# First raw-engine version of the sampled-softmax loss: row gathers, log-count correction, PSUM slot pipeline and final log-sum-exp

A Trainium2 kernel in raw Bass, reviewed for correctness before it was run.

## The reference

~~~python
import numpy as np
import jax
import jax.numpy as jnp
def _softmax(x, axis=-1):
    return jax.nn.softmax(x, axis=axis)
def _gelu(x):
    return jax.nn.gelu(x, approximate=True)
def _silu(x):
    return jax.nn.silu(x)
def _sigmoid(x):
    return jax.nn.sigmoid(x)
def _layernorm(x, axis=-1, eps=1e-05):
    m = jnp.mean(x, axis=axis, keepdims=True)
    v = jnp.var(x, axis=axis, keepdims=True)
    return (x - m) / jnp.sqrt(v + eps)
def _scatter_add(tgt, idx, src, axis=0):
    return tgt.at[idx].add(src)
def _segment_sum(src, seg, n):
    return jax.ops.segment_sum(src, seg, n)
kernel_name = 'mk_rec_standalone_d1_rec_r8_748985'
def setup_inputs(seed: int=0):
    np.random.seed(seed)
    _w = jnp.asarray
    def _rec_inputs():
        import jax
        import jax.numpy as jnp
        _rk = jax.random.key(seed)
        r_movie_id = jax.random.randint(jax.random.fold_in(_rk, 1), (2048, 1), 145, 999883, jnp.int32)
        r_target_movie_id = jax.random.randint(jax.random.fold_in(_rk, 2), (2048, 1), 238, 999973, jnp.int32)
        return (r_movie_id, r_target_movie_id)
    r_movie_id, r_target_movie_id = _rec_inputs()
    def _L0_rec_setup():
        import jax, jax.numpy as jnp
        import numpy as np
        VOCAB = 125000
        EMBED = 64
        BATCH = 1024
        NUM_SAMPLED = 1024
        NEG_INF = -1000000000.0
        def _log_uniform_expected_count(ids, num_sampled, range_max):
            idsf = ids.astype(jnp.float32)
            p = (jnp.log(idsf + 2.0) - jnp.log(idsf + 1.0)) / jnp.log(float(range_max) + 1.0)
            return -jnp.expm1(num_sampled * jnp.log1p(-p))
        key = jax.random.key(seed)
        k1, k2, k3, k4, k5, k6 = jax.random.split(key, 6)
        movie_id = jax.random.randint(k1, (BATCH, 1), 0, VOCAB, dtype=jnp.int32)
        target_movie_id = jax.random.randint(k2, (BATCH, 1), 0, VOCAB, dtype=jnp.int32)
        sampled_ids = jax.random.randint(k3, (NUM_SAMPLED,), 0, VOCAB, dtype=jnp.int32)
        front_emb = jax.random.normal(k4, (VOCAB, EMBED), dtype=jnp.float32) * 0.05
        after_emb = jax.random.normal(k5, (VOCAB, EMBED), dtype=jnp.float32) * 0.05
        after_bias = jax.random.normal(k6, (VOCAB,), dtype=jnp.float32) * 0.05
        return {'movie_id': movie_id, 'target_movie_id': target_movie_id, 'sampled_ids': sampled_ids, 'front_emb': front_emb, 'after_emb': after_emb, 'after_bias': after_bias}
    _L0_rec_all = _L0_rec_setup()
    _L0_rec_in = {k: v for k, v in _L0_rec_all.items() if k in ('sampled_ids', 'front_emb', 'after_emb', 'after_bias')}
    del _L0_rec_all
    return {'r_movie_id': r_movie_id, 'r_target_movie_id': r_target_movie_id, 'L0_rec_sampled_ids': _L0_rec_in['sampled_ids'], 'L0_rec_front_emb': _L0_rec_in['front_emb'], 'L0_rec_after_emb': _L0_rec_in['after_emb'], 'L0_rec_after_bias': _L0_rec_in['after_bias']}
def reference(r_movie_id, r_target_movie_id, L0_rec_sampled_ids, L0_rec_front_emb, L0_rec_after_emb, L0_rec_after_bias):
    import jax
    import jax.numpy as jnp
    def _L0_rec_ref(movie_id, target_movie_id, sampled_ids, front_emb, after_emb, after_bias):
        import jax, jax.numpy as jnp
        import numpy as np
        VOCAB = 125000
        EMBED = 64
        BATCH = 1024
        NUM_SAMPLED = 1024
        NEG_INF = -1000000000.0
        def _log_uniform_expected_count(ids, num_sampled, range_max):
            idsf = ids.astype(jnp.float32)
            p = (jnp.log(idsf + 2.0) - jnp.log(idsf + 1.0)) / jnp.log(float(range_max) + 1.0)
            return -jnp.expm1(num_sampled * jnp.log1p(-p))
        inputs = front_emb[movie_id[:, 0]]
        labels = target_movie_id[:, 0]
        true_w = after_emb[labels]
        true_b = after_bias[labels]
        samp_w = after_emb[sampled_ids]
        samp_b = after_bias[sampled_ids]
        true_logits = jnp.sum(inputs * true_w, axis=-1) + true_b
        sampled_logits = jnp.einsum('bd,sd->bs', inputs, samp_w) + samp_b
        true_logits = true_logits - jnp.log(_log_uniform_expected_count(labels, NUM_SAMPLED, VOCAB))
        sampled_logits = sampled_logits - jnp.log(_log_uniform_expected_count(sampled_ids, NUM_SAMPLED, VOCAB))[None, :]
        hits = sampled_ids[None, :] == labels[:, None]
        sampled_logits = jnp.where(hits, sampled_logits + NEG_INF, sampled_logits)
        logits = jnp.concatenate([true_logits[:, None], sampled_logits], axis=1)
        loss = jax.nn.logsumexp(logits, axis=1) - logits[:, 0]
        return loss
    y = _L0_rec_ref(r_movie_id, r_target_movie_id, L0_rec_sampled_ids, L0_rec_front_emb, L0_rec_after_emb, L0_rec_after_bias)
    return y
_drawn_inputs = setup_inputs
def setup_inputs(seed=0):
    import zlib
    import numpy as np
    out = dict(_drawn_inputs(seed))
    spreads = {}
    factors = {'L0_rec_front_emb': 8.0, 'L0_rec_after_emb': 8.0, 'L0_rec_after_bias': 7.005}
    for name, (base, spread) in spreads.items():
        noise = np.random.default_rng([zlib.crc32(name.encode()), seed]).standard_normal(out[name].shape)
        drawn = base * np.exp(spread * noise) if base else spread * noise
        out[name] = jnp.asarray(drawn.astype(out[name].dtype))
    for name, factor in factors.items():
        out[name] = (out[name] * factor).astype(out[name].dtype)
    return out
~~~

## The kernel

A first version; none has passed the check yet.

The kernel computes the sampled-softmax loss for 2048 examples against 1024 shared samples. Bias and log expected count are folded into a 65th embedding column, so one fp32 matmul yields the corrected sampled logits. VectorE rebuilds the logarithm step by step so that the rounding of log(id+2) − log(id+1) follows the reference. Sixteen batch tiles pass through four two-bank PSUM slots: TensorE transposes and multiplies, VectorE masks hits and takes the row maximum, and ScalarE exponentiates with a row sum. The true logit is merged at the end for all tiles at once.

~~~python
import math
import numpy as np
import concourse.bass as bass
from concourse import mybir
from concourse.alu_op_type import AluOpType as ALU
from contextlib import ExitStack
P = 128
VOCAB = 125000
EMBED = 64
AUG = EMBED + 1
SAMPLES = 1024
BATCH = 2048
SAMPLE_TILES = SAMPLES // P
TILES = BATCH // P
NEG_INF = -1e9
SLOTS = 4
GROUP = 4
BANK = 512
CORR = SAMPLE_TILES + TILES
SQRT_HALF = 0.70710677
LOG_P = (0.070376836, -0.1151461, 0.116769984)
LOG_Q = (-0.12420141, 0.14249323, -0.16668057)
LOG_R = (0.20000714, -0.24999994, 0.3333333)
LN2_LOW, LN2_HIGH = -0.00021219444, 0.6933594
def log_uniform_loss(nc, ids, sample_row, front, after, out):
    f32, i32 = mybir.dt.float32, mybir.dt.int32
    ACT = mybir.ActivationFunctionType
    AX = mybir.AxisListType
    ctx = ExitStack()
    with ctx:
        def sb(name, shape, dt=f32):
            return ctx.enter_context(nc.sbuf_tensor(name, shape, dt))
        def sem(name):
            return ctx.enter_context(nc.semaphore(name))
        LAB = SAMPLE_TILES
        MOV = SAMPLE_TILES + TILES
        COLS = MOV + TILES
        id_cols = sb("id_cols", [P, COLS], i32)
        wrap = sb("wrap", [P, COLS])
        wrapped = sb("wrapped", [P, COLS])
        rows = sb("rows", [P, COLS], i32)
        label = sb("label", [P, TILES])
        neg_label = sb("neg_label", [P, TILES])
        sample_ids = sb("sample_ids", [P, SAMPLES], i32)
        ident = sb("ident", [P, P])
        neg_inf = sb("neg_inf", [P, 1])
        ln_big = sb("ln_big", [P, 1])
        w_rows = sb("w_rows", [P, SAMPLE_TILES, AUG])
        x_rows = sb("x_rows", [P, TILES, AUG])
        t_rows = sb("t_rows", [P, TILES, AUG])
        wT = sb("wT", [AUG, SAMPLES])
        xT = sb("xT", [AUG, 2, P])
        masks = sb("masks", [P, TILES, SAMPLES])
        prod = sb("prod", [P, TILES, AUG])
        x12 = sb("x12", [P, 2 * CORR])
        expo = sb("expo", [P, 2 * CORR], i32)
        mant_i = sb("mant_i", [P, 2 * CORR], i32)
        small = sb("small", [P, 2 * CORR])
        expf = sb("expf", [P, 2 * CORR])
        mk = sb("mk", [P, 2 * CORR])
        r = sb("r", [P, 2 * CORR])
        r2 = sb("r2", [P, 2 * CORR])
        r3 = sb("r3", [P, 2 * CORR])
        pa = sb("pa", [P, 2 * CORR])
        pq = sb("pq", [P, 2 * CORR])
        pr = sb("pr", [P, 2 * CORR])
        half = sb("half", [P, 2 * CORR])
        logs = sb("logs", [P, 2 * CORR])
        diff = sb("diff", [P, CORR])
        tt = sb("tt", [P, CORR])
        ser = sb("ser", [P, CORR])
        et = sb("et", [P, CORR])
        quot = sb("quot", [P, CORR])
        sel = sb("sel", [P, CORR], i32)
        neg_id = sb("neg_id", [P, CORR])
        log_count = sb("log_count", [P, CORR])
        row_max = sb("row_max", [P, 2, TILES])
        neg_max = sb("neg_max", [P, TILES])
        sums = sb("sums", [P, TILES])
        dots = sb("dots", [P, TILES])
        top = sb("top", [P, TILES])
        shifted = sb("shifted", [P, 2, TILES])
        weights = sb("weights", [P, 2, TILES])
        total = sb("total", [P, TILES])
        log_total = sb("log_total", [P, TILES])
        loss = sb("loss", [P, TILES])
        logits = ctx.enter_context(nc.psum_tensor("logits", [P, SLOTS, SAMPLES], f32))
        ids_in = sem("ids_in")
        row_in = sem("row_in")
        rows_ok = sem("rows_ok")
        consts_ok = sem("consts_ok")
        ident_step = sem("ident_step")
        ident_ok = sem("ident_ok")
        labels_ok = sem("labels_ok")
        w_in = sem("w_in")
        x_in = [sem(f"x_in{k}") for k in range(GROUP)]
        t_in = [sem(f"t_in{k}") for k in range(GROUP)]
        step = sem("step")
        t_ready = sem("t_ready")
        et_ok = sem("et_ok")
        quot_ok = sem("quot_ok")
        log_count_ok = sem("log_count_ok")
        w_ok = sem("w_ok")
        w_turned = sem("w_turned")
        wT_ok = sem("wT_ok")
        x_turned = sem("x_turned")
        x_copied = sem("x_copied")
        logits_ok = sem("logits_ok")
        act_mask = sem("act_mask")
        act_square = sem("act_square")
        dve_mask = sem("dve_mask")
        max_ok = sem("max_ok")
        neg_ok = sem("neg_ok")
        exp_ok = sem("exp_ok")
        dot_ok = sem("dot_ok")
        shifted_ok = sem("shifted_ok")
        weights_ok = sem("weights_ok")
        total_ok = sem("total_ok")
        log_ok = sem("log_ok")
        loss_ok = sem("loss_ok")
        out_ok = sem("out_ok")
        on_act = lambda t: t % 4 < 2
        act_masks = [t for t in range(TILES) if on_act(t)]
        dve_masks = [t for t in range(TILES) if not on_act(t)]
        block = ctx.enter_context(nc.Block())
        @block.sync
        def _(sp):
            sp.dma_start(id_cols[:, :], ids).then_inc(ids_in, 16)
            sp.dma_start(sample_ids[:, :], sample_row.rearrange("(a n) -> a n", a=1).to_broadcast([P, SAMPLES])).then_inc(row_in, 16)
            sp.wait_ge(loss_ok, 1)
            sp.dma_start(out.rearrange("(p t) -> p t", t=TILES), loss[:, :]).then_inc(out_ok, 16)
            sp.wait_ge(out_ok, 16)
        @block.gpsimd
        def _(pool):
            pool.memset(ident[:, :], 0.0).then_inc(ident_step, 1)
            pool.memset(x_rows[:, :, EMBED], 1.0).then_inc(consts_ok, 1)
            pool.wait_ge(ident_step, 1)
            pool.affine_select(out=ident[:, :], in_=ident[:, :], compare_op=ALU.not_equal, fill=1.0,
                               base=0, pattern=[[-1, P]], channel_multiplier=1).then_inc(ident_ok, 1)
            def gather(dst, table, col):
                return pool.indirect_dma_start(dst, None, table,
                                               bass.IndirectOffsetOnAxis(ap=rows[:, col:col + 1], axis=0))
            pool.wait_ge(rows_ok, 1)
            for j in range(SAMPLE_TILES):
                gather(w_rows[:, j, :], after, j).then_inc(w_in, 16)
            for t in range(TILES):
                g, k = divmod(t, GROUP)
                if g:
                    pool.wait_ge(x_in[k], 16 * g)
                    pool.wait_ge(t_in[k], 16 * g)
                gather(x_rows[:, t, 0:EMBED], front, MOV + t).then_inc(x_in[k], 16)
                gather(t_rows[:, t, :], after, LAB + t).then_inc(t_in[k], 16)
        @block.tensor
        def _(pe):
            pe.wait_ge(ident_ok, 1)
            pe.wait_ge(consts_ok, 1)
            def turn_x(t):
                g, k = divmod(t, GROUP)
                pe.wait_ge(x_in[k], 16 * (g + 1))
                if t >= SLOTS:
                    pe.wait_ge(exp_ok, t - SLOTS + 1)
                nc.tensor.transpose(logits[0:AUG, t % SLOTS, 0:P], x_rows[:, t, :], ident[:, :]).then_inc(x_turned, 1)
            pe.wait_ge(w_ok, 1)
            for j in range(SAMPLE_TILES):
                m = nc.tensor.transpose(logits[0:AUG, SLOTS - 1, j * P:(j + 1) * P], w_rows[:, j, :], ident[:, :])
                if j % 4 == 3:
                    m.then_inc(w_turned, 1)
            turn_x(0)
            pe.wait_ge(wT_ok, 2)
            for t in range(TILES):
                if t + 1 < TILES:
                    turn_x(t + 1)
                pe.wait_ge(x_copied, t + 1)
                for h in range(2):
                    m = nc.tensor.matmul(logits[:, t % SLOTS, h * BANK:(h + 1) * BANK], xT[:, t % 2, :],
                                         wT[:, h * BANK:(h + 1) * BANK], start=True, stop=True)
                m.then_inc(logits_ok, 1)
        @block.scalar
        def _(act):
            nc.scalar.preload_act_table_set("natural_log_exp_and_others")
            made = [0]
            def square(t):
                nc.scalar.activation(masks[:, t, :], sample_ids[:, :], ACT.Square,
                                     bias=neg_label[:, t:t + 1], scale=1.0).then_inc(act_square, 1)
            def hit(t):
                made[0] += 1
                act.wait_ge(act_square, made[0])
                nc.scalar.activation(masks[:, t, :], masks[:, t, :], ACT.Exp, bias=ln_big[:, 0:1],
                                     scale=-256.0).then_inc(act_mask, 1)
            act.wait_ge(row_in, 16)
            act.wait_ge(labels_ok, 1)
            square(act_masks[0])
            square(act_masks[1])
            hit(act_masks[0])
            act.wait_ge(t_ready, 1)
            nc.scalar.activation(et[:, :], tt[:, :], ACT.Exp, scale=-1.0).then_inc(et_ok, 1)
            hit(act_masks[1])
            square(act_masks[2])
            act.wait_ge(quot_ok, 1)
            nc.scalar.activation(log_count[:, :], quot[:, :], ACT.Ln).then_inc(log_count_ok, 1)
            hit(act_masks[2])
            square(act_masks[3])
            hit(act_masks[3])
            todo = list(act_masks[4:])
            act.wait_ge(w_turned, 1)
            nc.scalar.copy(wT[:, 0:BANK], logits[0:AUG, SLOTS - 1, 0:BANK]).then_inc(wT_ok, 1)
            def copy_x(t):
                act.wait_ge(x_turned, t + 1)
                if t >= 2:
                    act.wait_ge(logits_ok, t - 1)
                nc.scalar.copy(xT[:, t % 2, :], logits[0:AUG, t % SLOTS, 0:P]).then_inc(x_copied, 1)
            copy_x(0)
            for t in range(TILES):
                if t + 1 < TILES:
                    copy_x(t + 1)
                act.wait_ge(max_ok, t + 1)
                nc.scalar.activation(logits[:, t % SLOTS, :], logits[:, t % SLOTS, :], ACT.Exp, bias=neg_max[:, t:t + 1],
                                     accum_out=sums[:, t:t + 1]).then_inc(exp_ok, 1)
                if todo:
                    if t % 2 == 0:
                        square(todo[0])
                    else:
                        hit(todo.pop(0))
            act.wait_ge(shifted_ok, 1)
            nc.scalar.activation(weights[:, :, :], shifted[:, :, :], ACT.Exp).then_inc(weights_ok, 1)
            act.wait_ge(total_ok, 1)
            nc.scalar.activation(log_total[:, :], total[:, :], ACT.Ln).then_inc(log_ok, 1)
        @block.vector
        def _(dve):
            done = [0]
            V = nc.vector
            def link(ins):
                done[0] += 1
                ins.then_inc(step, 1)
                dve.wait_ge(step, done[0])
            dve.wait_ge(ids_in, 16)
            link(V.tensor_scalar(wrap[:, :], id_cols[:, :], 0.0, float(VOCAB), ALU.is_lt, ALU.mult))
            link(V.scalar_tensor_tensor(wrapped[:, :], id_cols[:, :], float(VOCAB - 1), wrap[:, :], ALU.min, ALU.add))
            V.tensor_scalar(rows[:, :], wrapped[:, :], 0.0, None, ALU.max).then_inc(rows_ok, 1)
            V.memset(neg_inf[:, :], -NEG_INF)
            V.memset(ln_big[:, :], math.log(-NEG_INF))
            V.tensor_scalar(label[:, :], id_cols[:, LAB:MOV], 1.0, None, ALU.mult)
            link(V.tensor_scalar(neg_label[:, :], id_cols[:, LAB:MOV], -1.0, None, ALU.mult))
            V.tensor_scalar(neg_id[:, :], id_cols[:, 0:CORR], 0.0, 3e38, ALU.min, ALU.mult).then_inc(labels_ok, 1)
            V.tensor_scalar(x12[:, 0:CORR], id_cols[:, 0:CORR], 1.0, None, ALU.add)
            link(V.tensor_scalar(x12[:, CORR:], id_cols[:, 0:CORR], 2.0, None, ALU.add))
            bits = x12[:, :].bitcast(i32)
            V.tensor_scalar(expo[:, :], bits, 23, None, ALU.logical_shift_right)
            link(V.tensor_scalar(mant_i[:, :], bits, 0x7fffff, 0x3f000000, ALU.bitwise_and, ALU.bitwise_or))
            m = mant_i[:, :].bitcast(f32)
            V.tensor_scalar(small[:, :], m, SQRT_HALF, None, ALU.is_lt)
            link(V.scalar_tensor_tensor(mk[:, :], m, SQRT_HALF, m, ALU.is_lt, ALU.mult))
            V.scalar_tensor_tensor(expf[:, :], expo[:, :], 126.0, small[:, :], ALU.subtract, ALU.subtract)
            link(V.scalar_tensor_tensor(r[:, :], m, 1.0, mk[:, :], ALU.subtract, ALU.add))
            V.tensor_scalar(pa[:, :], r[:, :], LOG_P[0], LOG_P[1], ALU.mult, ALU.add)
            V.tensor_scalar(pq[:, :], r[:, :], LOG_Q[0], LOG_Q[1], ALU.mult, ALU.add)
            V.tensor_scalar(pr[:, :], r[:, :], LOG_R[0], LOG_R[1], ALU.mult, ALU.add)
            link(V.tensor_tensor(r2[:, :], r[:, :], r[:, :], ALU.mult))
            V.tensor_tensor(pa[:, :], pa[:, :], r[:, :], ALU.mult)
            V.tensor_tensor(pq[:, :], pq[:, :], r[:, :], ALU.mult)
            V.tensor_tensor(pr[:, :], pr[:, :], r[:, :], ALU.mult)
            V.scalar_tensor_tensor(half[:, :], r2[:, :], -0.5, r[:, :], ALU.mult, ALU.add)
            link(V.tensor_tensor(r3[:, :], r2[:, :], r[:, :], ALU.mult))
            link(V.scalar_tensor_tensor(pa[:, :], pa[:, :], LOG_P[2], r3[:, :], ALU.add, ALU.mult))
            link(V.scalar_tensor_tensor(pa[:, :], pq[:, :], LOG_Q[2], pa[:, :], ALU.add, ALU.add))
            link(V.tensor_tensor(pa[:, :], pa[:, :], r3[:, :], ALU.mult))
            link(V.scalar_tensor_tensor(pa[:, :], pr[:, :], LOG_R[2], pa[:, :], ALU.add, ALU.add))
            link(V.tensor_tensor(pa[:, :], pa[:, :], r3[:, :], ALU.mult))
            link(V.scalar_tensor_tensor(pa[:, :], expf[:, :], LN2_LOW, pa[:, :], ALU.mult, ALU.add))
            link(V.tensor_tensor(half[:, :], half[:, :], pa[:, :], ALU.add))
            link(V.scalar_tensor_tensor(logs[:, :], expf[:, :], LN2_HIGH, half[:, :], ALU.mult, ALU.add))
            link(V.tensor_tensor(diff[:, :], logs[:, CORR:], logs[:, 0:CORR], ALU.subtract))
            log_range = math.log(VOCAB + 1.0)
            c = [SAMPLES / (n * log_range ** n) for n in range(1, 7)]
            link(V.tensor_scalar(tt[:, :], diff[:, :], c[5], c[4], ALU.mult, ALU.add))
            link(V.tensor_tensor(tt[:, :], tt[:, :], diff[:, :], ALU.mult))
            for n in (3, 2, 1):
                link(V.scalar_tensor_tensor(tt[:, :], tt[:, :], c[n], diff[:, :], ALU.add, ALU.mult))
            link(V.scalar_tensor_tensor(tt[:, :], tt[:, :], c[0], diff[:, :], ALU.add, ALU.mult))
            e = [(-1.0) ** n / math.factorial(n + 1) for n in range(8)]
            V.tensor_scalar(sel[:, :], tt[:, :], 0.5, None, ALU.is_lt).then_inc(t_ready, 1)
            link(V.tensor_scalar(ser[:, :], tt[:, :], e[7], e[6], ALU.mult, ALU.add))
            link(V.tensor_tensor(ser[:, :], ser[:, :], tt[:, :], ALU.mult))
            for n in (5, 4, 3, 2, 1, 0):
                link(V.scalar_tensor_tensor(ser[:, :], ser[:, :], e[n], tt[:, :], ALU.add, ALU.mult))
            dve.wait_ge(et_ok, 1)
            link(V.tensor_scalar(quot[:, :], et[:, :], -1.0, 1.0, ALU.mult, ALU.add))
            link(V.copy_predicated(quot[:, :], sel[:, :], ser[:, :]))
            V.tensor_tensor(quot[:, :], quot[:, :], neg_id[:, :], ALU.add).then_inc(quot_ok, 1)
            todo = list(dve_masks)
            def make_mask():
                if todo:
                    t = todo.pop(0)
                    V.scalar_tensor_tensor(masks[:, t, :], sample_ids[:, :], label[:, t:t + 1],
                                           neg_inf[:, 0:1].to_broadcast([P, SAMPLES]), ALU.is_equal,
                                           ALU.mult).then_inc(dve_mask, 1)
            dve.wait_ge(row_in, 16)
            for _ in range(3):
                make_mask()
            dve.wait_ge(log_count_ok, 1)
            dve.wait_ge(w_in, 16 * SAMPLE_TILES)
            V.tensor_tensor(w_rows[:, :, EMBED], w_rows[:, :, EMBED], log_count[:, 0:SAMPLE_TILES],
                            ALU.subtract).then_inc(w_ok, 1)
            dve.wait_ge(w_turned, 2)
            V.tensor_copy(wT[:, BANK:], logits[0:AUG, SLOTS - 1, BANK:]).then_inc(wT_ok, 1)
            dve.wait_ge(consts_ok, 1)
            def top_logit(t):
                dve.wait_ge(logits_ok, t + 1)
                if on_act(t):
                    dve.wait_ge(act_mask, act_masks.index(t) + 1)
                else:
                    dve.wait_ge(dve_mask, dve_masks.index(t) + 1)
                V.tensor_tensor_reduce(out=logits[:, t % SLOTS, :], in0=logits[:, t % SLOTS, :], in1=masks[:, t, :],
                                       scale=1.0, scalar=-3e38, op0=ALU.subtract, op1=ALU.max,
                                       accum_out=row_max[:, 0, t:t + 1]).then_inc(neg_ok, 1)
            def negate(t):
                dve.wait_ge(neg_ok, t + 1)
                V.tensor_scalar(neg_max[:, t:t + 1], row_max[:, 0, t:t + 1], -1.0, None, ALU.mult).then_inc(max_ok, 1)
            def dot(t):
                g, k = divmod(t, GROUP)
                dve.wait_ge(x_in[k], 16 * (g + 1))
                dve.wait_ge(t_in[k], 16 * (g + 1))
                V.tensor_tensor_reduce(out=prod[:, t, :], in0=x_rows[:, t, :], in1=t_rows[:, t, :],
                                       scale=1.0, scalar=0.0, op0=ALU.mult, op1=ALU.add,
                                       accum_out=dots[:, t:t + 1]).then_inc(dot_ok, 1)
            for t in range(TILES):
                top_logit(t)
                negate(t)
                make_mask()
                if t >= 2:
                    if t > 2:
                        dve.wait_ge(dot_ok, t - 2)
                    dot(t - 2)
            for t in (TILES - 2, TILES - 1):
                dve.wait_ge(dot_ok, t)
                dot(t)
            dve.wait_ge(dot_ok, TILES)
            link(V.tensor_tensor(row_max[:, 1, :], dots[:, :], log_count[:, SAMPLE_TILES:], ALU.subtract))
            link(V.tensor_tensor(top[:, :], row_max[:, 0, :], row_max[:, 1, :], ALU.max))
            V.tensor_tensor(shifted[:, 0, :], row_max[:, 0, :], top[:, :], ALU.subtract)
            V.tensor_tensor(shifted[:, 1, :], row_max[:, 1, :], top[:, :], ALU.subtract).then_inc(shifted_ok, 1)
            dve.wait_ge(weights_ok, 1)
            dve.wait_ge(exp_ok, TILES)
            link(V.tensor_tensor(total[:, :], sums[:, :], weights[:, 0, :], ALU.mult))
            V.tensor_tensor(total[:, :], total[:, :], weights[:, 1, :], ALU.add).then_inc(total_ok, 1)
            dve.wait_ge(log_ok, 1)
            V.tensor_tensor(loss[:, :], log_total[:, :], shifted[:, 1, :], ALU.subtract).then_inc(loss_ok, 1)
def kernel(**inputs):
    import concourse.bacc as bacc
    from concourse.bass_utils import run_bass_kernel_spmd as run
    nc = bacc.Bacc("TRN2", target_bir_lowering=False, num_devices=1)
    got = {k: np.asarray(v) for k, v in inputs.items()}
    sampled = got["L0_rec_sampled_ids"]
    arrays = {
        "ids": np.concatenate([sampled.reshape(SAMPLE_TILES, P).T, got["r_target_movie_id"].reshape(P, TILES),
                               got["r_movie_id"].reshape(P, TILES)], axis=1),
        "sample_row": sampled,
        "front": got["L0_rec_front_emb"],
        "after": np.concatenate([got["L0_rec_after_emb"], got["L0_rec_after_bias"].reshape(VOCAB, 1)], axis=1),
    }
    arrays = {k: np.ascontiguousarray(a) for k, a in arrays.items()}
    args = [nc.dram_tensor(k, a.shape, mybir.dt.from_np(a.dtype), kind="ExternalInput").ap()
            for k, a in arrays.items()]
    out = nc.dram_tensor("out", (BATCH,), mybir.dt.float32, kind="ExternalOutput").ap()
    log_uniform_loss(nc, *args, out)
    return run(nc, [arrays], core_ids=[0]).results[0]["out"]
~~~

## The check

The check is the build for the chip, then a run in the instruction-level simulator with its race detector on. The run must end, and the outputs must be finite and agree with the reference within bounds. The ways it can end:

A. it passes
B. a data race: two accesses to the same memory (SBUF, PSUM or DRAM) that nothing orders, a PSUM bank conflict among them
C. a semaphore race: a wait that different increments can meet, or an increment or clear that is not ordered with a wait and can change what the wait sees
D. deadlock or hang: instructions wait on each other for ever, whether the build finds the cycle, the simulator stops, or the run times out
E. NaN or inf turns up in an output or on the way
F. wrong values: finite, but they differ from the reference by more than the check allows
G. a read of memory that was never written or still holds another tile's data, or an access out of bounds
H. the build refuses the kernel: no space, an operand or instruction that the hardware rules do not allow, or a check of the builder such as low-precision accumulation
I. the chip stops the program with an error

## The review, before the run

**PSUM slots.** `logits` is [128, 4, 1024] fp32, exactly 16 KiB per partition, so each slot is two banks. `turn_x(t)` for t ≥ 4 waits `exp_ok` ≥ t−3, so the exp of tile t−4 has finished; that exp itself follows VectorE through `max_ok`. Slot 3 first stages `wT`. `pe.wait_ge(wT_ok, 2)` precedes `turn_x(3)`, and both copies are needed to reach 2. ScalarE copies bank 6 after `w_turned` 1 while TensorE fills bank 7, so they do not collide. The matmul of tile t overwrites its staged transpose only after `x_copied` ≥ t+1.

**`xT` double buffer.** `copy_x(t)` waits `logits_ok` ≥ t−1, so matmuls 0..t−2 are done and buffer t%2 is free.

**Deadlock.** At loop index t, ScalarE needs transpose t+1, which needs exp t−3. It then needs `max_ok` t+1, which needs matmul t and therefore `copy_x(t)`, already issued. The startup chain `t_ready`, `et_ok`, `quot_ok`, `log_count_ok`, `w_ok`, `w_turned` has no cycle.

**Masks.** ScalarE makes tiles 0,1,4,5,8,9,12,13; the last four finish in its trips 1, 3, 5 and 7, before tiles 8, 9, 12 and 13 need them. VectorE makes three masks early and one per trip. Tile 7 needs the fourth, made in trip 0; tile 10 needs the fifth, made in trip 1. Each `hit` waits for its own `square`.

**Gather semaphores.** `w_in` is awaited only at its full total of 128. For `x_in[k]` and `t_in[k]`, the pool waits for 16·g before issuing the next gather on the same semaphore, so no partial counts mix. The memset of `x_rows[:, :, EMBED]` and the gathers into `0:EMBED` touch disjoint bytes. TensorE and VectorE both wait on `consts_ok`.

**VectorE dependencies.** Every read after write passes through `link`, follows a later linked instruction on the same in-order engine, or has a wait of its own, as each mask does on `dve_mask`. Examples are `label` and `neg_inf` behind `neg_label`, and `expo` behind `mant_i`. `negate` waits on `neg_ok`, and the final reductions wait on `dot_ok` and `exp_ok` at 16.

**Layout.** Sample j·128+p sits at `[p, j]` and lands at column j·128+p, matching `sample_row`. Batch p·16+t matches the output rearrangement. Rows are clamped to 0..124999 while raw labels feed the comparison and the count, as in the reference. Each matmul has K = 65 and N = 512, one bank.

**Masks and exponentials.** A miss on ScalarE gives exp(−256·d² + 20.7), zero in fp32 for d ≥ 1. A hit gives about 1e9. The 1−exp(−t) series has the right signs, and `sel` switches at 0.5. Initial value −3e38 is finite.

**Build.** Operands are fp32 or int32, all start at partition 0, and SBUF use is below 100 KiB per partition. VectorE takes one PSUM input at a time. `preload_act_table_set` and the `max` form of `tensor_tensor_reduce` cannot be confirmed from the text.

**Least trusted: the rebuilt logarithm.** Labels reach almost 999973. There log(x) is about 13.8, with fp32 spacing 2^-20 ≈ 9.54e-7, while the true difference is about 1.0e-6. The difference is thus one or two spacings, and one rounding flip moves a loss of roughly 5 by up to 0.69. The constants and operation order are those of the usual Cephes polynomial, split in three.

If the reference fuses multiply-adds, the low term changes by about 2^-31. That changes the rounded sum, on a grid of about 2^-25, in one or two percent of cases. About one in 32 of those crosses a final tie. This suggests a few labels at most out of 2048. A zero difference, hence Ln(0), would need a larger error, since even the largest id gives 1.05 spacings. Samples below 125000 have eight or more spacings, so they matter little.

Synchronisation and layout close cleanly. What remains is how the bounds treat a few shifted labels, and the unconfirmed builder calls.

A 0.67, B 0.04, C 0.02, D 0.02, E 0.02, F 0.13, G 0.02, H 0.07, I 0.01

Forecast: A

## The result

The version passed the check.

## Why

The run ended, the race detector reported nothing, and the outputs were finite and within the bounds. No earlier try and no run with a part left out is shown, so each slip below is worked from the code and is not run.

**PSUM slots.** `logits` fills all eight banks, two per slot. `pe.wait_ge(exp_ok, t - SLOTS + 1)` asks for t−3 exps, so the exp of tile t−4, the slot's last user, has finished. That exp itself waited on `max_ok`, which follows VectorE's pass over the slot. With `t - SLOTS` this wait would prove only tile t−5 finished, and the slot would then rest on ScalarE's program order: `copy_x(t - 2)`, which TensorE awaited one trip earlier, is issued after that exp.

**The `wT` staging.** Slot 3 holds the transposed sample rows first. ScalarE copies bank 6 and VectorE copies bank 7, and each adds one to `wT_ok`. `pe.wait_ge(wT_ok, 2)` can only be met by both. A wait for 1 could be met by ScalarE alone, and the first tile's second matmul could then read `wT[:, BANK:]` before it was written.

**`xT`.** For t ≥ 2, `act.wait_ge(logits_ok, t - 1)` covers matmuls 0 to t−2, so the last reader of buffer t%2 is done. Only the second matmul of a pair increments. That is enough because matmuls complete in program order (the Trainium skill, "TensorE: Matmul & The Clock Gate").

**Gathers.** The Trainium skill, "DMA: Bandwidth & Descriptors", says two transfers in flight on one semaphore can meet a wait for the first too early. `pool.wait_ge(x_in[k], 16 * g)` and its `t_in` twin keep one gather in flight per semaphore. `w_in` is shared by eight gathers but awaited only at 128, its full total. Dropping the waits under `if g:` would let a wait for 16 be met by increments of two gathers.

**Masks.** VectorE makes masks for tiles 2, 3 and 6 before its loop, then tile 7 in trip 0 and tile 10 in trip 1. ScalarE finishes the mask of tile 8 in trip 1. Each is made before the pass that needs it, so `act_mask` and `dve_mask` cannot block.

**VectorE chain.** `link` waits for the instruction it wraps. Unlinked writes are read only after a later wait on the same in-order queue, or after a semaphore on another engine.

**The logarithm.** Labels are drawn below 999973, and near that id log is about 13.8 with fp32 spacing 2^-20. The exact gap between the two logs is at least 1.048 spacings. Near that id the mantissa is about 0.954 and `r` about −0.046, so the sum before the last add is near −0.05, with spacing 2^-28. The product `expf * LN2_HIGH` is exact, since 0.6933594 stands for 355/512.

The error before the last rounding is therefore about 0.004 spacings per log, far below the spare 0.048. As the id falls, that sum moves to grids of 2^-27, 2^-26 and 2^-25, which are 0.008, 0.016 and 0.031 spacings, while the gap is by then at least about 1.06, 1.12 and 1.27 spacings. So `diff` cannot become zero and `Ln` does not see zero from it. Rounding `diff` one spacing away from the reference would move a loss by up to about 0.69.

**`neg_id`.** `ALU.min` with 0.0 gives zero for every non-negative id, so the factor 3e38 multiplies zero and the added term vanishes.

**Not settled.** The bounds are not printed, nor is the number of labels, if any, that rounded differently from the reference. How the reference's log rounds is not shown either. The numerical margin is unknown.

## On a chip

The Trainium skill, "ScalarE: Activation LUTs", says Exp is a spline measured up to 165 units in the last place off, so the mask heights, row sums and final logarithms may differ on a chip; how closely the simulator models this is not shown. The rebuilt logarithm avoids those tables, but its agreement with the reference may depend on how VectorE rounds each of the two operations of an instruction, and nothing shown tests that on hardware.

## The review in hindsight

The forecast was right. The deciding step was counting each wait as "which tile is finished": `exp_ok` at t−3, `logits_ok` at t−1, `wT_ok` at 2. Those counts closed the reuse of PSUM slots, `xT` and slot 3, and the startup chain was followed to its end. It also placed the remaining risk well, in the rounding of log(id+2) − log(id+1), and sized a flip at up to 0.69.

Two gaps are real. First, it never mentions `neg_id`, where a factor of 3e38 feeds `quot` just before `Ln`. The inputs make that term zero, but a review hunting for NaN or inf should close it by a line.

Second, the claim that a zero difference "would need a larger error" leaves just under 0.05 spacings of slack at the largest id, and the review gives no error bound there. Its own 2^-25 grid belongs to larger reduced values. Near id 999973 the grid is 2^-28, and that is what makes the claim hold there.

The builder calls it could not confirm, `preload_act_table_set` and the `max` form of `tensor_tensor_reduce`, were accepted.

## What to carry to other kernels

In a hand-synchronised pipeline, turn each wait count into the last tile it proves finished, and compare that with the last user of the slot or buffer about to be written. Where several producers or DMAs share a semaphore, check whether a wait asks for the full total or whether at most one transfer can be in flight; otherwise ask which increments could meet it. When a kernel subtracts two nearly equal logarithms, work out the gap in fp32 spacings and the rounding error at the same input, at the largest one and across the range below it, since both change with the input.
